# A change to a kernel

A Trainium2 kernel in raw Bass. Each change is traced through the code before it is run; then its result is given, and at the end why.

## The inputs

From the reference program:

~~~python
kernel_name = 'mk_gps_d1_gnn_r8_f9cb1d'
~~~

The reference program's inputs, by name, type and shape:

~~~text
x: float32 [1250, 1024]
src: int32 [40000]
dst: int32 [40000]
L0_gnn_W: float32 [1024, 1024]
L0_gnn_b: float32 [1024]
L0_mix_Wq: float32 [1024, 1024]
L0_mix_bq: float32 [1024]
L0_mix_Wk: float32 [1024, 1024]
L0_mix_bk: float32 [1024]
L0_mix_Wv: float32 [1024, 1024]
L0_mix_bv: float32 [1024]
L0_mix_Wo: float32 [1024, 1024]
L0_mix_bo: float32 [1024]
L0_ffn_clip_x: float32 [1]
L0_ffn_clip_down: float32 [1]
L0_ffn_w_gate: float32 [352, 1024]
L0_ffn_w_up: float32 [352, 1024]
L0_ffn_w_down: float32 [1024, 352]
~~~

## The kernel

This version passes the check below. Parts that the changes do not touch are left out, as marked.

~~~python
from contextlib import ExitStack
import concourse.bass as bass
from concourse import mybir
ALU = mybir.AluOpType
ACT = mybir.ActivationFunctionType
AX = mybir.AxisListType
F32 = mybir.dt.float32
F16 = mybir.dt.float16
BF16 = mybir.dt.bfloat16
# ... lines 10 to 15 stand in the diff
T = -(-N // P)
LAST = N - (T - 1) * P
NP = T * P
K = D // P
# ... lines 20 to 27 left out
G = 3
# ... lines 29 to 31 left out
FF = 352
FB = -(-FF // P)
FR = [min(P, FF - P * b) for b in range(FB)]
# ... lines 35 to 43 stand in the diff
COUNT_MAX = 2048
ROUNDS = -(-(E + 1) // COUNT_MAX)
assert E == EC * C and CP >= C and T == 10
def gps_layer(nc, x, src, dst, gnn_W, gnn_b, Wq, bq, Wk, bk, Wv, bv, Wo, bo,
              clip_x, clip_down, w_gate, w_up, w_down, out):
    with ExitStack() as ctx:
        def sb(name, shape, dt):
            return ctx.enter_context(nc.sbuf_tensor(name, shape, dt))
        def sems(*names):
            return {n: ctx.enter_context(nc.semaphore(n)) for n in names}
        bank = [ctx.enter_context(nc.psum_tensor(f"bank{i}", [P, HALF], F32)) for i in range(8)]
# ... lines 55 to 66 stand in the diff
            if len(dims) == 2:
                a = a.rearrange("p (a b) -> p a b", b=dims[1])
            if len(dims) == 3:
                a = a.rearrange("p (a b c) -> p a b c", b=dims[1], c=dims[2])
            return a
        slot_at = [2 * SLOT, 3 * SLOT, 0, SLOT]
        w16 = [part(slot_at[i % 4], K, 2, HALF, dt=F16) for i in range(8)]
        XIN = 4 * SLOT
        x_in = [part(XIN + i * D, D) for i in range(2)]
        RAW = XIN + 2 * D
        w_raw = [part(0 if i == 1 else RAW, K, HALF) for i in range(8)]
        QT = RAW + SLOT
# ... lines 79 to 84 left out
        XT = QT + T * D
# ... lines 86 to 93 left out
        x2 = part(QT - D, T, D)
# ... lines 95 to 97 left out
        raw = [part(i * D, D) for i in range(2)]
        at = 2 * D
# ... lines 100 to 103 left out
        d_row = part(at, D)
        at += D
        ones_m = part(at, P)
        diag = part(at + P, 4, P)
        assert at + 5 * P <= 2 * SLOT
        C0 = XT
        H0 = 2 * SLOT
# ... lines 111 to 123 stand in the diff
        base_row = sb("base_row", [1, CP], I32)
        iota_w = sb("iota_w", [P, G, WC], BF16)
        iota_p = sb("iota_p", [P, P], BF16)
        hot_dst_mem = sb("hot_dst", [P, D], BF16)
        hot_dst = hot_dst_mem[:, 0:2 * G * WC].rearrange("p (i g w) -> p i g w", i=2, g=G)
        raw16 = [part(XT + 2 * SLOT + T * P, D, dt=BF16), hot_dst_mem[:, :]]
        hot_src = sb("hot_src", [P, 2, G, P], BF16)
        src_col = sb("src_col", [P, 2, G], F32)
# ... lines 132 to 149 stand in the diff
        ones_r = sb("ones_r", [1, P], F32)
        S = sems("consts", "pool_step", "edges_in", "bias_in", "x_in0", "x_in1", "dve_step",
                 *[f"w_in{i}_{c}" for i in range(8) for c in range(2)], "ln_step", "var_ready", "rstd_ready", "edges_ready",
                 "edges_T", "columns", "scratch_set", "ln_done", "xT_full", "xT_hi", "xT_lo", "w_hi", "w_lo", "kv_full", "kv_evac",
                 "k_relu", "kv_done", "q_full", "q_relu", "q_hi", "q_lo", "g_full", "h_hi", "h_lo", "hot_dst_ready",
                 "hot_src_ready", "adj_mm", "adj_added", "counts_set")
        SE = sems("e_hot", "e_mm")
        SM = sems("wo_in0", "wo_in1", "gb_in", "bo_in", "kvs", "sources", "deg_full", "deg_ready", "dinv", "prod_full",
                  "m_hi", "m_lo", "max_col", "max_T")
# ... lines 159 to 174 stand in the diff
            with eng.Fori(2, T // 2 - 1) as t2:
                for par in range(2):
                    tile(0, 2 * t2 + par, par, t2)
# ... lines 178 to 185 left out
        def kv_halves(h, t, groups):
            half = 0 if isinstance(t, int) and (h, t) == (0, 2) else len(groups) // 2
# ... lines 188 to 193 left out
        def q_groups(c, q, j):
            n = Q_GROUPS[c] // 8
            extra = Q_GROUPS[c] % 8 // 4
            first = T * KV_GROUPS + (T - 2) * LATE_GROUPS + sum(Q_GROUPS[:c]) + q * (Q_GROUPS[c] // 2)
# ... lines 198 to 218 stand in the diff
        y_bank = bank[0:2] + bank[6:8] + bank[2:6]
        block = ctx.enter_context(nc.Block())
        @block.sync
        def _(sp):
            halves = [(w, h) for h, ws in ((0, (Wk, Wv)), (1, (Wk, Wv)), (0, (Wq,)), (1, (Wq,)), (0, (gnn_W,)), (1, (gnn_W,)))
                      for w in ws]
            def load_w(i):
                w, h = halves[i]
                for c in range(2):
                    if i >= 2:
                        sp.wait_ge(S["w_lo"], c + 1 if i == 2 else 2 * i - 1 + c)
# ... lines 230 to 261 left out
            sp.wait_ge(SM["deg_full"], 1)
            sp.wait_ge(SM["max_col"], 1)
            load_wo(0)
            sp.wait_ge(S["g_full"], T)
            load_wo(1)
            sp.wait_ge(SM["prod_full"], PAIRS)
            sp.dma_start(gb_b, gnn_b.rearrange("(a n) -> a n", a=1).broadcast_to([P, D])).then_inc(SM["gb_in"], 16)
            sp.dma_start(x_t[0], x[0:P, :]).then_inc(SB["xb_in0"], 16)
            sp.dma_start(x_t[1], x[P:2 * P, :]).then_inc(SB["xb_in1"], 16)
            sp.wait_ge(SM["prod_full"], 2 * PAIRS)
            sp.dma_start(bo_b, bo.rearrange("(a n) -> a n", a=1).broadcast_to([P, D])).then_inc(SM["bo_in"], 16)
            def load_piece(i):
                kind, a, b = pieces[i]
# ... lines 275 to 305 stand in the diff
                sp.dma_start(out[bass.ds(P * t, rows), :],
                             x2[0:rows, bass.ds(t, 1), :].rearrange("p a d -> p (a d)")).then_inc(SC["stored"], 16)
            with sp.Fori(0, T - 1) as t:
                store_out(t, P)
            store_out(T - 1, LAST)
            sp.wait_ge(SC["stored"], 16 * T)
        @block.gpsimd
        def _(pool):
            pool.memset(ident[:, :], 0.0).then_inc(S["pool_step"], 1)
# ... lines 315 to 341 left out
            def tile(h, t, par, t2):
                if h == 0 and not (isinstance(t, int) and t >= T - 2):
                    inverse_deviation(t + 2)
                for g, i in kv_groups(h, t, par):
                    after_group(g, i)
# ... lines 347 to 353 left out
            pool.tensor_tensor(dinv, dinv, half_neg, ALU.pow).then_inc(SM["dinv"], 1)
            pool.wait_ge(SM["dinv"], 1)
            pool.tensor_scalar(dinv_up, dinv, H_UP / (X_UP * W_UP), None, ALU.mult).then_inc(SM["dinv"], 1)
            pool.tensor_scalar(dinv_down, dinv, 1.0 / H_UP, None, ALU.mult).then_inc(SM["dinv"], 1)
            pool.wait_ge(SM["bo_in"], 16)
            def tile_b(t, par, t2):
# ... lines 360 to 375 stand in the diff
                pe.wait_ge(S["ln_done"], t + 1)
                for j in range(2):
                    if not (isinstance(t, int) and t == 0):
# ... lines 379 to 408 left out
            def kv_product(h, t, par):
                s = T * h + t
                fixed = isinstance(t, int)
                rows = LAST if fixed and t == T - 1 else P
# ... lines 413 to 439 left out
            def tile(h, t, par, t2):
                s = T * h + t
                fixed = isinstance(t, int)
                beside_k, beside_v = kv_halves(h, t, kv_groups(h, t, par))
                pe.wait_ge(S["kv_evac"], 2 * s - 1)
                node_unit(2 * h, t, proj[0], S["kv_full"], beside_k, fresh_x=(h == 0), fresh_w=(h == 1 and fixed and t == 0))
                if fixed and s == 2:
                    kv_product(0, 0, 0)
                if fixed and t == 0:
                    kv_product(0, T - 1, 1)
                else:
                    kv_product(h, t - 1, 1 - par)
                if h == 0 and not (fixed and t == T - 1):
                    if fixed and t == 2:
                        pe.wait_ge(S["columns"], 5)
                    transposes(t + 1, 1 - par)
                pe.wait_ge(S["kv_evac"], 2 * s)
                node_unit(2 * h + 1, t, proj[1], S["kv_full"], beside_v, fresh_w=(h == 1 and fixed and t == 0))
# ... lines 458 to 526 left out
            def piece(i):
# ... lines 528 to 542 left out
                last.then_inc(SF["wT_full"], 1)
                if kind == "down":
                    for k in range(2):
                        kk = a + k
                        pe.wait_ge(SF["diag"], kk + 1)
                        pe.matmul(kv_acc[kk // 4][:, (kk % 4) * P:(kk % 4 + 1) * P], ones_m, diag[:, kk % 4, :],
# ... lines 549 to 557 stand in the diff
                        last = pe.matmul(agg[n][:, :], a_t[par][:, s, :], h16[:, s, b * D + n * HALF:b * D + (n + 1) * HALF],
                                         start=(fresh and s == 0 and b == 0), stop=(s == T - 1 and b == 1),
                                         skip_group_check=True)
# ... lines 561 to 567 stand in the diff
                    with pe.Fori(0, ROUNDS - 1) as r:
                        pe.wait_ge(SB["a_more"], t * (ROUNDS - 1) + r + 1)
                        aggregate(0, False)
                        aggregate(1, False).then_inc(SB["a_more_used"], 1)
# ... lines 572 to 578 stand in the diff
                    for k in range(K):
                        for a, b in ((0, 0), (0, 1), (1, 0)):
                            q_k = qT[:, bass.ds(t, 1), a * K + k, :].rearrange("p a n -> p (a n)")
                            last = pe.matmul(proj[n][:, :], q_k, m16[b][:, k, n * HALF:(n + 1) * HALF],
# ... lines 583 to 595 stand in the diff
                if t >= 2:
                    pe.wait_ge(SC["qT_moved"], t - 1)
                for k in range(K):
                    last = pe.transpose(o[:, k * P:(k + 1) * P], q16[t % 2][:, k * P:(k + 1) * P], ident16[:, :])
                last.then_inc(SC["qT_full"], 1)
            def gate_up(u):
# ... lines 602 to 608 stand in the diff
                for m in range(2):
                    for k in range(K):
                        last = pe.matmul(pair[m][0:n, 0:w], wguT[:, 2 * k + m, b * P:b * P + n],
                                         xqT[:, k, c0:c0 + w], start=(k == 0), stop=(k == K - 1))
                    last.then_inc(SC["gate_full"], 1)
# ... lines 614 to 624 stand in the diff
                    for b in range(FB):
                        r = FR[b]
                        last = pe.matmul(y_bank[2 * (t % 4) + n][:, :], hq[0:r, b, t * P:(t + 1) * P],
                                         wdT[0:r, b, n * HALF:(n + 1) * HALF], start=(b == 0), stop=(b == FB - 1))
                    last.then_inc(SC["y_full"], 1)
        @block.scalar
        def _(act):
            def xT_high(t):
                for j in range(2):
                    act.wait_ge(S["xT_full"], 2 * t + j + 1)
                    act.wait_ge(S["consts"], 1)
                    act.activation(xT[:, 4 * j:4 * j + 4, bass.ds(t * P, P)], tp[j][:, :].rearrange("p (k n) -> p k n", n=P),
                                   ACT.Copy, scale=X_UP).then_inc(S["xT_hi"], 1)
            def weight_high(i, c):
# ... lines 639 to 643 left out
                act.activation(w16[i][:, 4 * c:4 * c + 4, 0, :], w_raw[i][:, 4 * c:4 * c + 4, :], ACT.Copy,
                               scale=W_UP).then_inc(S["w_hi"], 1)
# ... lines 646 to 657 left out
            def tile(h, t, par, t2):
                fixed = isinstance(t, int)
                i = weights_beside(h, t)
                relu_k(T * h + t, par)
                if h == 0 and not (fixed and t == T - 1):
                    xT_high(t + 1)
                if i:
                    weight_high(i, 0)
                    weight_high(i, 1)
# ... lines 667 to 680 left out
            for h in range(2):
                with act.Fori(0, T // 2) as t2:
                    for par in range(2):
# ... lines 684 to 686 left out
                        act.activation(h16[:, bass.ds(t, 1), h * HALF:(h + 1) * HALF].rearrange("p a n -> p (a n)"),
                                       proj[par][:, :], ACT.Copy, scale=dinv_up[:, bass.ds(t, 1)]).then_inc(S["h_hi"], 1)
            for i in range(2 * PAIRS):
                n, p = i // PAIRS, i % PAIRS
                act.wait_ge(SM["prod_full"], i + 1)
                act.activation(m16[0][:, p, n * HALF:(n + 1) * HALF], m_bank[i % 4][:, :], ACT.Copy).then_inc(SM["m_hi"], 1)
            act.wait_ge(SC["c_step"], 1)
            def piece16(i):
                rows, columns = (FR[pieces[i][2]], D) if pieces[i][0] == "gu" else (P, 2 * FF)
# ... lines 696 to 703 stand in the diff
                    piece16(i + 1)
                act.wait_ge(SF["wT_full"], i + 1)
                o = tp[i % 2][:, :].bitcast(BF16).rearrange("p (k n) -> p k n", n=P)
                if kind == "gu":
                    n = FR[b]
                    act.activation(wguT.rearrange("p (k m) f -> p k m f", m=2)[:, :, a, b * P:b * P + n], o[:, :, 0:n],
                                   ACT.Copy).then_inc(SF["wT_moved"], 1)
                else:
                    for j0, j1 in ((0, FB - 1), (FB - 1, FB)):
                        n = FR[j0]
                        act.activation(wdT[0:n, j0:j1, a * P:(a + 2) * P],
                                       o[0:n, 2 * j0:2 * j1, :].rearrange("p (j k) n -> p j (k n)", k=2),
                                       ACT.Copy).then_inc(SF["wT_moved"], 1)
# ... lines 717 to 727 stand in the diff
                act.activation(xqT[:, :, t * P:(t + 1) * P],
                               tp[t % 2][:, :].bitcast(BF16).rearrange("p (k n) -> p k n", n=P),
                               ACT.Copy).then_inc(SC["qT_moved"], 1)
                if t in AFFINE_AFTER:
                    affine(AFFINE_AFTER[t])
            def silu(u):
                c, b = UNIT[u]
# ... lines 735 to 741 stand in the diff
                               scale=gus[0:n, b:b + 1]).then_inc(SC["silu"], 1)
# ... lines 743 to 757 stand in the diff
            def step(ins):
                steps[0] += 1
                ins.then_inc(S["dve_step"], 1)
                dve.wait_ge(S["dve_step"], steps[0])
            def deviation(n, par, n2):
                x_n = x_in[par]
                dve.wait_ge(S[f"x_in{par}"], 16 * n2 + 16)
                for h in range(2):
                    dve.bn_stats(stats[:, h, :], x_n[:, h * HALF:(h + 1) * HALF]).then_inc(S["ln_step"], 1)
                dve.drain()
                dve.bn_aggr(mv, stats[:, :, :].rearrange("p a b -> p (a b)")).then_inc(S["ln_step"], 1)
                dve.wait_ge(S["ln_step"], 3 * n + 3)
                dve.tensor_scalar(var_eps, mv[:, 1:2], EPS, None, ALU.add).then_inc(S["var_ready"], 1)
# ... lines 771 to 787 left out
            def kv_evac(h, t, j, par):
# ... lines 789 to 799 left out
                dve.scalar_tensor_tensor(o[par], acc[:, :], 1.0 / (X_UP * W_UP), b[:, h * HALF:(h + 1) * HALF],
                                         ALU.mult, ALU.add).then_inc(S["kv_evac"], 1)
# ... lines 802 to 808 stand in the diff
            step(dve.memset(loT[:, C:], 0.0))
            step(dve.memset(base_row[:, C:], 0))
            dve.nop().then_inc(SC["c_step"], 1)
            dve.nop().then_inc(S["q_lo"], 2)
            dve.nop().then_inc(SB["a_more_used"], 1)
# ... lines 814 to 850 left out
            dve.tensor_copy(loT[0:EC, 0:C], agg[1][0:EC, 0:C]).then_inc(S["columns"], 1)
            dve.tensor_copy(keyT[0:EC, 0:C], agg[0][0:EC, 0:C]).then_inc(S["columns"], 1)
            dve.tensor_copy(bq_c[:, :], tp[0][:, C:C + K]).then_inc(S["columns"], 1)
            dve.tensor_reduce(flags[:, 0:1], tp[1][0:1, 0:C], AX.X, ALU.max).then_inc(S["columns"], 1)
# ... lines 855 to 858 left out
            def count(g, i):
# ... lines 860 to 863 left out
                for k in range(G):
                    c, at = g * G + k, starts[k]
# ... lines 866 to 873 left out
            def tile(h, t, par, t2):
                fixed = isinstance(t, int)
                beside_k, beside_v = kv_halves(h, t, kv_groups(h, t, par))
                i = weights_beside(h, t)
                ahead = h == 0 and not (fixed and t >= T - 2)
                if ahead:
                    deviation(t + 2, par, t2 + 1)
                for g in beside_k[:-1]:
                    count(*g)
                if ahead:
                    normalise(t + 2, par)
                kv_evac(h, t, 0, par)
                for g in beside_k[-1:]:
                    count(*g)
                if h == 0 and not (fixed and t == T - 1):
                    xT_low(t + 1)
                if i:
                    weight_low(i, 0)
                for g in beside_v[:-1]:
                    count(*g)
                kv_evac(h, t, 1, par)
                count(*beside_v[-1])
                if i:
                    weight_low(i, 1)
# ... lines 898 to 919 left out
            with dve.If(span >= W):
                with dve.Fori(1, WINDOWS) as k:
# ... lines 922 to 925 left out
                    with dve.Fori(0, C) as c:
# ... lines 927 to 930 left out
                        at = dve.value_load(base_row[0:1, bass.ds(c, 1)], min_val=0, max_val=N * T)
# ... lines 932 to 937 left out
            for j in range(4):
                dve.tensor_reduce(sources[:, j * NS:(j + 1) * NS], by_node[:, j * NS:(j + 1) * NS, :], AX.X,
                                  ALU.add).then_inc(S["dve_step"], 1)
# ... lines 941 to 943 left out
            dve.nop().then_inc(SM["sources"], 1)
            step(dve.tensor_reduce(m_col, sources, AX.X, ALU.max))
            dve.nop().then_inc(SM["max_col"], 1)
            dve.wait_ge(SM["deg_full"], 1)
            dve.tensor_scalar(dinv, agg[0][:, 0:T], 1.0, None, ALU.max).then_inc(SM["deg_ready"], 1)
# ... lines 949 to 956 stand in the diff
                acc = kv_acc[b][:, :].rearrange("p (q n) -> p q n", n=P)
                for h in range(2):
                    r = slice(h * DH, (h + 1) * DH)
                    dve.tensor_scalar(kvs[r, 4 * b:4 * b + 4, r], acc[r, :, r], M_UP / (N * DH), None,
                                      ALU.mult).then_inc(SM["kvs"], 1)
            def counts_tile(t):
                return counts[:, bass.ds(t * P * T, P * T)].rearrange("p (n s) -> p s n", s=T)
            def a_tile(t, par):
                dve.tensor_scalar(a_t[par], counts_tile(t), float(COUNT_MAX), None, ALU.min).then_inc(SB["a_ready"], 1)
            for h in range(2):
                with dve.Fori(0, T // 2) as t2:
                    for par in range(2):
# ... lines 969 to 972 left out
                        dve.scalar_tensor_tensor(low, proj[par][:, :], dinv_up[:, bass.ds(t, 1)], high, ALU.mult,
                                                 ALU.subtract).then_inc(S["h_lo"], 1)
            for i in range(2 * PAIRS):
# ... lines 976 to 978 left out
                dve.tensor_tensor(m16[1][:, p, s], m_bank[i % 4][:, :], m16[0][:, p, s], ALU.subtract).then_inc(SM["m_lo"], 1)
                if i == 1:
                    a_tile(0, 0)
            dve.wait_ge(SM["prod_full"], 2 * PAIRS)
            step(dve.memset(ones_m, 1.0))
# ... lines 984 to 1016 stand in the diff
                beside(0)
                with dve.If(most > COUNT_MAX):
                    with dve.Fori(0, ROUNDS - 1) as r:
                        dve.wait_ge(SB["agg_full"], 2 * t + 2)
                        dve.wait_ge(SB["a_more_used"], t * (ROUNDS - 1) + r + 1)
                        dve.tensor_scalar(counts_tile(t), counts_tile(t), float(-COUNT_MAX), 0.0, ALU.add, ALU.max)
                        dve.drain()
                        dve.tensor_scalar(a_t[par], counts_tile(t), float(COUNT_MAX), None, ALU.min).then_inc(SB["a_more"], 1)
                    dve.wait_ge(SB["a_more_used"], (t + 1) * (ROUNDS - 1) + 1)
                    dve.memset(stats[:, 0, 0:1], 0.0)
                beside(1)
                dve.wait_ge(SB["x_bias"], t + 1)
                for n in range(2):
                    s = slice(n * HALF, (n + 1) * HALF)
                    dve.wait_ge(SB["agg_full"], 2 * t + n + 1)
                    dve.scalar_tensor_tensor(agg[n][:, :], agg[n][:, :], dinv_down[:, bass.ds(t, 1)], gb_b[:, s],
                                             ALU.mult, ALU.add)
                    dve.drain()
                    dve.scalar_tensor_tensor(x_t[par][:, s], agg[n][:, :], 0.0, x_t[par][:, s], ALU.max,
                                             ALU.add).then_inc(SB["agg_moved"], 1)
                for n in range(2):
                    s = slice(n * HALF, (n + 1) * HALF)
                    beside(2 + n)
                    dve.drain()
                    dve.wait_ge(SB["mix_full"], 2 * t + n + 1)
                    dve.scalar_tensor_tensor(row_x2[:, s], proj[n][:, :], 1.0 / M_UP, x_t[par][:, s], ALU.mult,
# ... lines 1043 to 1101 stand in the diff
                                         gus[0:n, FB + b:FB + b + 1], sg[0:n, u % 2, 0:w], ALU.mult,
                                         ALU.mult).then_inc(SC["up_moved"], 1)
                if u > 0:
                    h_max(u - 1)
                if u == len(UNIT) - 1:
                    h_max(u)
# ... lines 1108 to 1139 stand in the diff
def kernel(**inputs):
# ... lines 1141 to 1147 stand in the diff
        arrays[f"in_{name}"] = a
        args.append(nc.dram_tensor(f"in_{name}", a.shape, mybir.dt.from_np(a.dtype), kind="ExternalInput").ap())
    out = nc.dram_tensor("out_x", (N, D), F32, kind="ExternalOutput").ap()
# ... lines 1151 to 1153 left out
~~~

## The check

Each version is built for the chip and then run in the instruction-level simulator with its race detector on. The run must end, and the outputs must be finite and agree with the reference within bounds. A version can fail by a data race, a semaphore race, a deadlock, NaN or inf, wrong values, a read of memory that it has not written, or a refusal by the build. The simulator fills memory that was never written with NaN and refuses most reads of bytes that still belong to an earlier tile.

## Change 1, to the kernel above

~~~diff
--- before.py
+++ after.py
@@ -10,6 +10,7 @@
 I32 = mybir.dt.int32
 U32 = mybir.dt.uint32
 U16 = mybir.dt.uint16
+I8 = mybir.dt.int8
 P = 128
 HALF = 512
 N, D = 1250, 1024
@@ -35,9 +36,9 @@
 QMAX = 127.0
 MAGIC = 1.5 * 2.0 ** 23
 EPS = 1e-5
-Y_DVE = 320
+Y_DVE = [304] * (T - 1) + [560]
 EB = [(0, P), (P, P), (2 * P, C - 2 * P)]
-NCH = [(256 * c, 256) for c in range(5)]
+NCH = [(0, 256), (256, 512), (768, 256), (1024, N - 1024)]
 QCH = [(0, 4), (4, 3), (7, 3)]
 X_UP = W_UP = 2.0 ** 8
 M_UP, H_UP = 2.0 ** 8, 2.0 ** 4
@@ -55,12 +56,13 @@
         proj, kv_acc, tp, agg = bank[0:2], bank[2:4], bank[4:6], bank[6:8]
         m_bank = tp + proj
         SLOT = K * HALF
-        mem = sb("mem", [P, 8 * SLOT + 11 * D], F32)
+        EXTRA = 8 * SLOT + 11 * D
+        mem = sb("mem", [P, EXTRA + 2 * P + 1024 + 2 * D // 4 + FB * NP // 4], F32)
         def part(at, *dims, dt=F32):
             size = 1
             for d in dims:
                 size *= d
-            words = size * (2 if dt in (F16, BF16) else 4) // 4
+            words = size * {F16: 2, BF16: 2, I8: 1}.get(dt, 4) // 4
             a = mem[:, at:at + words]
             if dt != F32:
                 a = a.bitcast(dt)
@@ -111,13 +113,19 @@
         xqT = part(C0, K, NP, dt=BF16)
         C0 += K * NP // 2
         sg = part(C0, 2, HALF)
-        q_c = [part(C0 + D + i * D, D) for i in range(2)] + [part(RAW + i * D, D) for i in range(2)]
         q16 = [part(C0 + 3 * D + i * D // 2, D, dt=BF16) for i in range(2)]
         assert C0 + 4 * D <= XT + T * D
         hT = part(H0, FB, NP)
         hq = part(H0 + FB * NP, FB, NP, dt=BF16)
         y_t = [part(H0 + FB * NP * 3 // 2 + i * D, D) for i in range(4)]
         assert FB * NP * 3 // 2 + 4 * D <= T * D
+        max_diag = part(EXTRA, 2, P)
+        at = EXTRA + 2 * P
+        q8 = [part(at + i * D // 4, D, dt=I8) for i in range(4)]
+        at += D
+        raw8 = [part(at + i * D // 4, D, dt=I8) for i in range(2)]
+        at += 2 * D // 4
+        h8 = part(at, FB, NP, dt=I8)
         counts = sb("counts", [P, NP * T], U16)
         keyT = sb("keyT", [P, CP + 2 * G], F32)
         loT = sb("loT", [P, CP + 2 * G], F32)
@@ -132,18 +140,19 @@
         ident = sb("ident", [P, P], F32)
         ident16 = sb("ident16", [P, P], BF16)
         stats = sb("stats", [P, 2, 6], F32)
-        cols = sb("cols", [P, 192], F32)
+        cols = sb("cols", [P, 256], F32)
         col_at = [0]
         def col(n=1):
             col_at[0] += n
             return cols[:, col_at[0] - n:col_at[0]]
         mv, var_eps, exponent, rstd = col(2), col(), col(), col()
+        mvs, ln, xn = col(2 * T), col(2 * T), col(2 * T)
         half_neg, dinv, dinv_up, dinv_down = col(T), col(T), col(T), col(T)
-        ln_mean, ln_rstd, mx, m_col, ones, neg_magic, magic = col(T), col(T), col(T), col(), col(), col(), col()
-        s_x, rs_x, s_d, rs_d = col(), col(), col(), col()
-        xn_scale, xn_shift, x_top, x_low, x_ends = col(T), col(T), col(2), col(2), col(2)
+        ln_rstd, ln_shift, xn_scale, xn_shift = ln[:, 0:T], ln[:, T:2 * T], xn[:, 0:T], xn[:, T:2 * T]
+        mx, m_col, ones, s_d, rs_d, max_inv = col(T), col(), col(), col(), col(), col()
+        x_ends, x_dev, dev = col(4), col(4), col()
         e_min, e_span = col(4), col(4)
-        wsc, wrc, gus, mh = col(2 * FB + K), col(2 * FB + K), col(2 * FB), col(15)
+        wsc, wrc, gus, mh = col(2 * FB + K), col(2 * FB + K), col(2 * FB), col(FB * len(NCH))
         bq_c = sb("bq_c", [P, K], F32)
         clip = sb("clip", [P, 8], F32)
         flags = sb("flags", [1, 2], I32)
@@ -159,16 +168,11 @@
         SB = sems("xb_in0", "xb_in1", "x_bias", "a_ready", "mix_full", "agg_full", "mix_moved", "agg_moved",
                   "b_var", "b_rstd", "b_max", "a_more", "a_more_used")
         SF = sems("raw_in0", "raw_in1", "wq_ready", "w16_ready", "wT_full", "wT_moved", "diag", "drow_full")
-        SC = sems("clip_in", "c_step", "m_ready", "m_all", "exp", "h_max", "h_scaled", "d_row", "h_pad", "xn_columns", "affine", "q_ready", "qT_full",
+        SC = sems("clip_in", "c_step", "m_prev", "m_ready", "m_all", "exp", "silu_table", "h_max", "h_rs", "h_8", "d_row", "gus", "xn_columns", "affine", "q_ready", "qT_full",
                   "qT_moved", "gate_full", "silu", "up_moved", "h_rounded", "hq", "y_full", "y_moved", "y_ready0", "y_ready1", "stored")
-        def over_tiles(eng, tile):
-            tile(0, 0, 0)
-            tile(1, 1, 0)
-            with eng.Fori(1, T // 2 - 1) as t2:
-                for par in range(2):
-                    tile(2 * t2 + par, par, t2)
-            tile(T - 2, 0, T // 2 - 1)
-            tile(T - 1, 1, T // 2 - 1)
+        def over_tiles(tile):
+            for t in range(T):
+                tile(t, t % 2, t // 2)
         def kv_tiles(eng, tile):
             for t in (2, 3):
                 tile(0, t, t % 2, t // 2)
@@ -198,21 +202,17 @@
             at = j * n + j // 2 * extra
             return [(first + at + i, (at + i) % 2) for i in range(n + extra * (j % 2))]
         pieces = [("gu", m, b) for m in range(2) for b in range(FB)] + [("down", k, 0) for k in range(0, K, 2)]
-        slots = [(0, 2), (0, 3), (1, 0), (1, 2), (1, 3), (T - 2, 0), (T - 2, 2), (T - 2, 3), (T - 1, 1), (T - 1, 2)]
-        pe_slots = [(0, 3), (1, 0), (1, 1), (1, 3), (T - 2, 0), (T - 2, 1), (T - 2, 3), (T - 1, 0), (T - 1, 2), (T - 1, 3)]
+        slots = [(t, 2) for t in range(6)] + [(6, 0), (6, 3), (7, 2), (8, 2)]
+        pe_slots = [(t + 1, 1) for t in range(6)] + [(6, 3), (7, 1), (8, 1), (9, 1)]
         moves_of = [1 if kind == "gu" else 2 for kind, _, _ in pieces]
         UNIT = [(c, b) for c in range(len(NCH)) for b in range(FB)]
-        HQ_PARTS = [(0, P), (P, 3 * P), (4 * P, 4 * P), (8 * P, 2 * P)]
+        HQ_PARTS = [(0, P), (P, P), (2 * P, 2 * P), (4 * P, 3 * P), (7 * P, 3 * P)]
         WEIGHTS_AFTER = {(1, K - 1): ((6, 0), (6, 1)), (2, 1): ((7, 0),), (2, 2): ((7, 1),)}
         LOWS_AFTER = {(1, K - 1): ((6, 0),), (2, 0): ((6, 1),), (2, 1): ((7, 0),), (2, 2): ((7, 1),)}
         Q = [("q", t) for t in range(T)]
         U = [("u", u) for u in range(len(UNIT))]
-        PE_FFN = Q[:2]
-        for c in range(4):
-            PE_FFN = PE_FFN + U[3 * c:3 * c + 1] + Q[2 * c + 2:2 * c + 3] + U[3 * c + 1:3 * c + 2] + Q[2 * c + 3:2 * c + 4] + U[3 * c + 2:3 * c + 3]
-        PE_FFN = PE_FFN + U[12:]
-        ACT_FFN = PE_FFN
-        DVE_FFN = Q[:4] + U[:2] + Q[4:5] + U[2:4] + Q[5:6] + U[4:5] + Q[6:7] + U[5:7] + Q[7:8] + U[7:8] + Q[8:9] + U[8:10] + Q[9:] + U[10:]
+        PE_FFN = Q[:2] + U[:1] + Q[2:4] + U[1:2] + Q[4:5] + U[2:3] + Q[5:6] + U[3:4] + Q[6:7] + U[4:5] + Q[7:8] + U[5:7] + Q[8:9] + U[7:8] + Q[9:] + U[8:]
+        DVE_FFN = Q[:4] + U[:1] + Q[4:5] + U[1:2] + Q[5:6] + U[2:3] + Q[6:7] + U[3:4] + Q[7:8] + U[4:5] + Q[8:9] + U[5:6] + Q[9:] + U[6:]
         AFFINE_AFTER = {0: 5, 2: 7, 4: 9}
         def weights_beside(h, t):
             return {(0, T - 2): 2, (0, T - 1): 3, (1, 0): 4, (1, 1): 5}.get((h, t)) if isinstance(t, int) else None
@@ -275,31 +275,20 @@
                 if i < 2:
                     sp.wait_ge(SM["prod_full"], 2 * PAIRS)
                 else:
-                    sp.wait_ge(SF["w16_ready"], i - 1)
+                    sp.wait_ge(SF["wq_ready"], i - 1)
                 if kind == "gu":
                     sp.dma_start(raw[i % 2][0:FR[b], :], (w_gate, w_up)[a][b * P:b * P + FR[b], :]).then_inc(SF[f"raw_in{i % 2}"], 16)
                 else:
                     sp.dma_start(raw[i % 2][:, 0:2 * FF].rearrange("p (k i) -> p k i", i=FF),
                                  w_down[a * P:(a + 2) * P, :].rearrange("(k p) i -> p k i", p=P)).then_inc(SF[f"raw_in{i % 2}"], 16)
-            LOADS = {0: range(2, 4), 1: range(4, 7), T - 2: range(7, 10)}
             load_piece(0)
             load_piece(1)
-            def tile(t, par, t2):
-                fixed = isinstance(t, int)
-                if fixed and t in LOADS:
-                    for i in LOADS[t]:
-                        load_piece(i)
-                if not (fixed and t >= T - 2):
-                    sp.wait_ge(SB["b_max"], t + 1)
-                    rows = LAST if fixed and t == T - 3 else P
-                    sp.dma_start(x_t[par][0:rows, :], x[bass.ds(P * t + 2 * P, rows), :]).then_inc(SB[f"xb_in{par}"], 16)
-            tile(0, 0, 0)
-            tile(1, 1, 0)
-            with sp.Fori(1, T // 2 - 2) as t2:
-                for par in range(2):
-                    tile(2 * t2 + par, par, t2)
-            for t in range(T - 4, T):
-                tile(t, t % 2, t // 2)
+            for t in range(T - 2):
+                for i in {6: (8, 9), 7: ()}.get(t, (t + 2,)):
+                    load_piece(i)
+                sp.wait_ge(SB["b_max"], t + 1)
+                rows = LAST if t == T - 3 else P
+                sp.dma_start(x_t[t % 2][0:rows, :], x[P * (t + 2):P * (t + 2) + rows, :]).then_inc(SB[f"xb_in{t % 2}"], 16)
             def store_out(t, rows):
                 for n in range(2):
                     sp.wait_ge(SC[f"y_ready{n}"], t + 1)
@@ -360,16 +349,13 @@
                 pool.wait_ge(SB[f"xb_in{par}"], 16 * t2 + 16)
                 pool.tensor_tensor(x_t[par], x_t[par], bo_b, ALU.add).then_inc(SB["x_bias"], 1)
                 pool.wait_ge(SB["b_var"], t + 1)
-                pool.tensor_tensor(rstd, var_eps, exponent, ALU.pow).then_inc(SB["b_rstd"], 1)
-            over_tiles(pool, tile_b)
-            pool.wait_ge(SB["agg_full"], 2 * T)
-            pool.wait_ge(SB["b_rstd"], T)
-            pool.memset(hT[96:P, FB - 1, :], 0.0).then_inc(SC["h_pad"], 1)
+                pool.tensor_tensor(ln_rstd[:, t:t + 1], var_eps, exponent, ALU.pow).then_inc(SB["b_rstd"], 1)
+            over_tiles(tile_b)
             for t in range(T):
+                s = slice(Y_DVE[t], D)
                 pool.wait_ge(SC["y_moved"], 2 * t + 2)
                 pool.wait_ge(S["consts"], 3)
-                pool.tensor_tensor(x2[:, t, Y_DVE:D], x2[:, t, Y_DVE:D], y_t[t % 4][:, Y_DVE:D],
-                                   ALU.add).then_inc(SC["y_ready1"], 1)
+                pool.tensor_tensor(x2[:, t, s], x2[:, t, s], y_t[t % 4][:, s], ALU.add).then_inc(SC["y_ready1"], 1)
         @block.tensor
         def _(pe):
             def transposes(t, par):
@@ -549,9 +535,8 @@
                                   start=(kk % 4 == 0), stop=True, skip_group_check=True).then_inc(SF["drow_full"], 1)
             agg_matmuls = [(s, b) for s in range(T) for b in range(2)]
             def tile_b(t, par, t2):
-                fixed = isinstance(t, int)
                 def beside(product):
-                    if fixed and (t, product) in pe_slots:
+                    if (t, product) in pe_slots:
                         piece(pe_slots.index((t, product)))
                 def aggregate(n, fresh):
                     for s, b in agg_matmuls:
@@ -561,7 +546,7 @@
                     return last
                 pe.wait_ge(SB["a_ready"], t + 1)
                 for n in range(2):
-                    if not (fixed and t == 0):
+                    if t > 0:
                         pe.wait_ge(SB["agg_moved"], 2 * t - 1 + n)
                     aggregate(n, True).then_inc(SB["agg_full"], 1)
                 with pe.If(most > COUNT_MAX):
@@ -572,7 +557,7 @@
                 beside(0)
                 beside(1)
                 for n in range(2):
-                    if fixed and t == 0:
+                    if t == 0:
                         pe.wait_ge(SM["m_lo"], 2 * PAIRS)
                     else:
                         pe.wait_ge(SB["mix_moved"], 2 * t - 1 + n)
@@ -583,13 +568,16 @@
                                              start=(k == 0 and a == b), stop=(k == K - 1 and a == 1))
                     last.then_inc(SB["mix_full"], 1)
                     beside(2 + n)
+                    if (t, n) == (T - 1, 0):
+                        pe.wait_ge(SC["d_row"], 2)
+                        pe.wait_ge(SC["m_prev"], 1)
+                        pe.matmul(bank[2][:, 0:P], ones_m, max_diag[:, 0, :], start=True, stop=True)
             pe.wait_ge(SM["max_col"], 2)
             most = pe.value_load(flags[0:1, 1:2], min_val=0, max_val=E + 1)
-            over_tiles(pe, tile_b)
-            def broadcast(i):
-                pe.wait_ge(SC["m_ready"], i + 1)
-                pe.matmul(bank[6][:, 0:P], ones_m, diag[:, 0, :], start=True, stop=True).then_inc(SC["m_all"], 1)
-            broadcast(0)
+            over_tiles(tile_b)
+            pe.wait_ge(SC["m_ready"], 1)
+            pe.matmul(bank[2][:, P:P + LAST], ones_m[0:LAST, :], max_diag[0:LAST, 1, 0:LAST], start=True,
+                      stop=True).then_inc(SC["m_all"], 1)
             def xq_tile(t):
                 o = tp[t % 2][:, :].bitcast(BF16)
                 pe.wait_ge(SC["q_ready"], t + 1)
@@ -602,7 +590,7 @@
                 c, b = UNIT[u]
                 (c0, w), n = NCH[c], FR[b]
                 pair = (bank[0:2], bank[6:8])[u % 2]
-                pe.wait_ge(SC["qT_moved"], (c0 + w) // P)
+                pe.wait_ge(SC["qT_moved"], -(-(c0 + w) // P))
                 if u >= 2:
                     pe.wait_ge(SC["silu"], u - 1)
                     pe.wait_ge(SC["up_moved"], u - 1)
@@ -614,11 +602,11 @@
             pe.wait_ge(SF["wT_moved"], sum(moves_of))
             for what, i in PE_FFN:
                 xq_tile(i) if what == "q" else gate_up(i)
-            broadcast(1)
-            pe.wait_ge(SC["d_row"], 2)
+            pe.wait_ge(SC["m_ready"], 2)
+            pe.matmul(bank[2][:, 0:P], ones_m, max_diag[:, 0, :], start=True, stop=True).then_inc(SC["m_all"], 1)
             for t in range(T):
-                if t in (0, 1, 4, 8):
-                    pe.wait_ge(SC["hq"], {0: 1, 1: 2, 4: 3, 8: 4}[t])
+                if t in (0, 1, 2, 4, 7):
+                    pe.wait_ge(SC["hq"], {0: 1, 1: 2, 2: 3, 4: 4, 7: 5}[t])
                 for n in range(2):
                     if t >= 4:
                         pe.wait_ge(SC["y_moved"], 2 * t + n - 7)
@@ -696,8 +684,8 @@
                 act.wait_ge(SF["wq_ready"], i + 1)
                 if i >= 2:
                     act.wait_ge(SF["wT_full"], i - 1)
-                act.activation(raw16[i % 2][0:rows, 0:columns], raw[i % 2][0:rows, 0:columns], ACT.Identity,
-                               bias=neg_magic[0:rows]).then_inc(SF["w16_ready"], 1)
+                act.activation(raw16[i % 2][0:rows, 0:columns], raw8[i % 2][0:rows, 0:columns],
+                               ACT.Copy).then_inc(SF["w16_ready"], 1)
             piece16(0)
             for i, (kind, a, b) in enumerate(pieces):
                 if i + 1 < len(pieces):
@@ -717,11 +705,11 @@
             act.wait_ge(SF["drow_full"], K)
             for j in range(2):
                 act.activation(d_row[:, j * HALF:(j + 1) * HALF], kv_acc[j][:, :], ACT.Copy).then_inc(SC["d_row"], 1)
-            act.activation(clip[:, 7:8], clip[:, 6:7], ACT.Silu)
+            act.activation(clip[:, 7:8], clip[:, 6:7], ACT.Silu).then_inc(SC["silu_table"], 1)
             def affine(t):
                 if t >= 4:
                     act.wait_ge(SC["q_ready"], t - 3)
-                act.activation(q_c[t % 4], x2[:, t, :], ACT.Identity, bias=xn_shift[:, t:t + 1],
+                act.activation(q8[t % 4], x2[:, t, :], ACT.Identity, bias=xn_shift[:, t:t + 1],
                                scale=xn_scale[:, t:t + 1]).then_inc(SC["affine"], 1)
             def xq_tile(t):
                 act.wait_ge(SC["qT_full"], t + 1)
@@ -735,7 +723,7 @@
                 w, n = NCH[c][1], FR[b]
                 act.wait_ge(SC["gate_full"], 2 * u + 1)
                 if u == 0:
-                    act.wait_ge(SC["xn_columns"], 2)
+                    act.wait_ge(SC["gus"], 1)
                 if u >= 2:
                     act.wait_ge(SC["up_moved"], u - 1)
                 act.activation(sg[0:n, u % 2, 0:w], (bank[0], bank[6])[u % 2][0:n, 0:w], ACT.Silu,
@@ -743,15 +731,13 @@
             act.wait_ge(SC["xn_columns"], 1)
             affine(1)
             affine(3)
-            for what, i in ACT_FFN:
+            for what, i in PE_FFN:
                 xq_tile(i) if what == "q" else silu(i)
-            for i, (c0, w) in enumerate(HQ_PARTS):
-                a = hT[:, :, c0:c0 + w]
-                if i > 0:
-                    act.wait_ge(SC["exp"], 2)
-                    act.activation(a, a, ACT.Identity, bias=magic, scale=rs_d).then_inc(SC["h_scaled"], 1)
-                act.wait_ge(SC["h_rounded"], i + 1)
-                act.activation(hq[:, :, c0:c0 + w], a, ACT.Identity, bias=neg_magic).then_inc(SC["hq"], 1)
+            act.wait_ge(SC["h_rs"], 1)
+            for i, (c0, w) in enumerate(HQ_PARTS[1:]):
+                act.activation(h8[:, :, c0:c0 + w], hT[:, :, c0:c0 + w], ACT.Copy, scale=rs_d).then_inc(SC["h_8"], 1)
+                act.wait_ge(SC["h_8"], i + 1)
+                act.activation(hq[:, :, c0:c0 + w], h8[:, :, c0:c0 + w], ACT.Copy).then_inc(SC["hq"], 1)
         @block.vector
         def _(dve):
             steps = [0]
@@ -802,7 +788,7 @@
             for e in (e_dst, e_src):
                 dve.memset(e[EB[2][1]:P, 2, :], 0.0).then_inc(S["scratch_set"], 1)
             step(dve.memset(cols[:, :], 0.0))
-            for c, value in ((neg_magic, -MAGIC), (magic, MAGIC), (clip[:, 6:7], 0.0), (ones, 1.0), (exponent, -0.5), (half_neg, -0.5)):
+            for c, value in ((ones, 1.0), (exponent, -0.5), (half_neg, -0.5)):
                 step(dve.memset(c, value))
             step(dve.memset(ones_r[:, :], 1.0))
             step(dve.memset(keyT[:, C:], -1.0))
@@ -949,8 +935,8 @@
             dve.wait_ge(SM["max_T"], 1)
             dve.tensor_reduce(flags[:, 1:2], agg[1][0:1, 0:P], AX.X, ALU.max).then_inc(SM["max_col"], 1)
             dve.wait_ge(SC["exp"], 1)
-            step(dve.tensor_scalar(clip[:, 4:6], clip[:, 2:4], 1.0, QMAX, ALU.add, ALU.mult))
-            step(dve.reciprocal(clip[:, 4:6], clip[:, 4:6]))
+            step(dve.tensor_scalar(clip[:, 6:8], clip[:, 2:4], 1.0, QMAX, ALU.add, ALU.mult))
+            step(dve.reciprocal(clip[:, 4:6], clip[:, 6:8]))
             step(dve.memset(kvs, 0.0))
             dve.wait_ge(S["kv_done"], 2 * T)
             for b in range(2):
@@ -984,33 +970,33 @@
             dve.wait_ge(SM["gb_in"], 16)
             dve.wait_ge(SM["max_col"], 2)
             most = dve.value_load(flags[0:1, 1:2], min_val=0, max_val=E + 1)
-            def weight_scale(i, w, n):
+            def weight_scale(i, w, w8, n):
                 step(dve.tensor_reduce(wsc[0:n, i:i + 1], w, AX.X, ALU.max, apply_absolute_value=True))
                 step(dve.tensor_scalar(wsc[0:n, i:i + 1], wsc[0:n, i:i + 1], 1.0 / QMAX, None, ALU.mult))
                 step(dve.reciprocal(wrc[0:n, i:i + 1], wsc[0:n, i:i + 1]))
-                step(dve.tensor_scalar(w, w, wrc[0:n, i:i + 1], MAGIC, ALU.mult, ALU.add))
-                step(dve.tensor_scalar(w, w, MAGIC + QMAX, MAGIC - QMAX - 1.0, ALU.min, ALU.max))
+                step(dve.tensor_scalar(w8, w, wrc[0:n, i:i + 1], None, ALU.mult))
             def piece(i):
                 kind, a, b = pieces[i]
                 dve.wait_ge(SF[f"raw_in{i % 2}"], 16 * (i // 2 + 1))
+                if i >= 2:
+                    dve.wait_ge(SF["w16_ready"], i - 1)
                 if kind == "gu":
-                    weight_scale(FB * a + b, raw[i % 2][0:FR[b], :], FR[b])
+                    weight_scale(FB * a + b, raw[i % 2][0:FR[b], :], raw8[i % 2][0:FR[b], :], FR[b])
                 else:
                     for k in range(2):
                         kk = a + k
-                        weight_scale(2 * FB + kk, raw[i % 2][:, k * FF:(k + 1) * FF], P)
+                        weight_scale(2 * FB + kk, raw[i % 2][:, k * FF:(k + 1) * FF], raw8[i % 2][:, k * FF:(k + 1) * FF], P)
                         if kk >= 4:
                             dve.wait_ge(SF["drow_full"], kk - 3)
                         dve.tensor_scalar(diag[:, kk % 4, :], ident[:, :], wsc[:, 2 * FB + kk:2 * FB + kk + 1], None,
                                           ALU.mult).then_inc(SF["diag"], 1)
                 dve.nop().then_inc(SF["wq_ready"], 1)
             def tile_b(t, par, t2):
-                fixed = isinstance(t, int)
-                last_tile = fixed and t == T - 1
+                last_tile = t == T - 1
                 rows = LAST if last_tile else P
                 row_x2 = x2[:, bass.ds(t, 1), :].rearrange("p a d -> p (a d)")
                 def beside(product):
-                    if fixed and (t, product) in slots:
+                    if (t, product) in slots:
                         piece(slots.index((t, product)))
                 if not last_tile:
                     a_tile(t + 1, 1 - par)
@@ -1043,59 +1029,59 @@
                                              ALU.add).then_inc(SB["mix_moved"], 1)
                     dve.drain()
                     dve.bn_stats(stats[:, n, :], row_x2[:, s])
-                    for top, op in ((x_top, ALU.max), (x_low, ALU.min)):
-                        dve.tensor_reduce(top[0:rows, n:n + 1], row_x2[0:rows, s], AX.X, op)
+                    for end, op in ((n, ALU.max), (2 + n, ALU.min)):
+                        dve.tensor_reduce(x_ends[0:rows, end:end + 1], row_x2[0:rows, s], AX.X, op)
                 dve.drain()
-                dve.bn_aggr(mv, stats[:, :, :].rearrange("p a b -> p (a b)"))
+                mean, var = [mvs[:, 2 * t + i:2 * t + i + 1] for i in range(2)]
+                dve.bn_aggr(mvs[:, 2 * t:2 * t + 2], stats[:, :, :].rearrange("p a b -> p (a b)"))
                 dve.drain()
-                dve.tensor_scalar(var_eps, mv[:, 1:2], EPS, None, ALU.add).then_inc(SB["b_var"], 1)
-                dve.tensor_tensor(x_ends[:, 0:1], x_top[:, 0:1], x_top[:, 1:2], ALU.max)
-                dve.tensor_tensor(x_ends[:, 1:2], x_low[:, 0:1], x_low[:, 1:2], ALU.min)
-                dve.tensor_copy(ln_mean[:, bass.ds(t, 1)], mv[:, 0:1])
+                dve.tensor_scalar(var_eps, var, EPS, None, ALU.add).then_inc(SB["b_var"], 1)
+                dve.tensor_scalar(x_dev, x_ends, mean, None, ALU.subtract)
+                dve.drain()
+                dve.tensor_reduce(dev, x_dev, AX.X, ALU.max, apply_absolute_value=True)
                 dve.drain()
                 dve.wait_ge(SB["b_rstd"], t + 1)
-                dve.tensor_scalar(x_ends, x_ends, mv[:, 0:1], rstd, ALU.subtract, ALU.mult)
-                dve.tensor_copy(ln_rstd[:, bass.ds(t, 1)], rstd)
-                dve.drain()
-                dve.tensor_reduce(mx[0:rows, bass.ds(t, 1)], x_ends[0:rows, :], AX.X, ALU.max,
-                                  apply_absolute_value=True).then_inc(SB["b_max"], 1)
-            over_tiles(dve, tile_b)
-            def scale(i, columns, dst, rdst):
-                step(dve.tensor_reduce(m_col, columns, AX.X, ALU.max))
-                if i == 0:
-                    dve.wait_ge(SF["drow_full"], K)
-                dve.tensor_scalar(diag[:, 0, :], ident[:, :], m_col, None, ALU.mult).then_inc(SC["m_ready"], 1)
+                if last_tile:
+                    dve.tensor_scalar(max_diag[0:LAST, 1, 0:LAST], ident[0:LAST, 0:LAST], dev[0:LAST], ln_rstd[0:LAST, t:t + 1],
+                                      ALU.mult, ALU.mult).then_inc(SC["m_ready"], 1)
+                else:
+                    dve.tensor_tensor(mx[:, t:t + 1], dev, ln_rstd[:, t:t + 1], ALU.mult)
+                dve.scalar_tensor_tensor(ln_shift[:, t:t + 1], mean, -1.0, ln_rstd[:, t:t + 1], ALU.mult,
+                                         ALU.mult).then_inc(SB["b_max"], 1)
+                if t == T - 2:
+                    dve.drain()
+                    step(dve.tensor_reduce(m_col, mx[:, 0:T - 1], AX.X, ALU.max))
+                    dve.tensor_scalar(max_diag[:, 0, :], ident[:, :], m_col, None, ALU.mult).then_inc(SC["m_prev"], 1)
+            over_tiles(tile_b)
+            def broadcast_max(i, columns):
                 dve.wait_ge(SC["m_all"], i + 1)
-                step(dve.tensor_reduce(dst, bank[6][:, 0:P], AX.X, ALU.max))
-                step(dve.tensor_tensor(dst, dst, clip[:, 4 + i:5 + i], ALU.mult))
-                step(dve.reciprocal(rdst, dst))
+                step(dve.tensor_reduce(m_col, bank[2][:, 0:columns], AX.X, ALU.max))
+                step(dve.reciprocal(max_inv, m_col))
             dve.wait_ge(SB["b_max"], T)
-            scale(0, mx, s_x, rs_x)
-            step(dve.tensor_scalar(xn_scale, ln_rstd, rs_x, None, ALU.mult))
-            step(dve.scalar_tensor_tensor(xn_shift, ln_mean, -1.0, xn_scale, ALU.mult, ALU.mult))
+            broadcast_max(0, P + LAST)
+            step(dve.tensor_scalar(xn, ln, max_inv, clip[:, 6:7], ALU.mult, ALU.mult))
             dve.nop().then_inc(SC["xn_columns"], 1)
             def xq_tile(t):
-                q = q_c[t % 4]
                 if t % 2 == 0:
-                    step(dve.tensor_scalar(q, x2[:, t, :], xn_scale[:, t:t + 1], xn_shift[:, t:t + 1], ALU.mult, ALU.add))
+                    step(dve.tensor_scalar(q8[t % 4], x2[:, t, :], xn_scale[:, t:t + 1], xn_shift[:, t:t + 1], ALU.mult, ALU.add))
                 else:
                     dve.wait_ge(SC["affine"], t // 2 + 1)
-                step(dve.tensor_scalar(q, q, MAGIC, MAGIC + QMAX, ALU.add, ALU.min))
                 if t >= 2:
                     dve.wait_ge(SC["qT_full"], t - 1)
-                dve.tensor_scalar(q16[t % 2], q, MAGIC - QMAX - 1.0, -MAGIC, ALU.max, ALU.add).then_inc(SC["q_ready"], 1)
+                dve.tensor_copy(q16[t % 2], q8[t % 4]).then_inc(SC["q_ready"], 1)
             xq_tile(0)
-            dve.tensor_scalar(gus, wsc[:, 0:2 * FB], s_x, None, ALU.mult).then_inc(SC["xn_columns"], 1)
-            dve.wait_ge(SC["h_pad"], 1)
+            dve.tensor_scalar(gus, wsc[:, 0:2 * FB], m_col, clip[:, 4:5], ALU.mult, ALU.mult).then_inc(SC["gus"], 1)
             def h_max(u):
                 c, b = UNIT[u]
                 (c0, w), n = NCH[c], FR[b]
                 dve.wait_ge(SC["up_moved"], u + 1)
-                dve.tensor_reduce(mh[0:n, u:u + 1], hT[0:n, b, c0:min(c0 + w, N)], AX.X, ALU.max,
+                dve.tensor_reduce(mh[0:n, u:u + 1], hT[0:n, b, c0:c0 + w], AX.X, ALU.max,
                                   apply_absolute_value=True).then_inc(SC["h_max"], 1)
             def up(u):
                 c, b = UNIT[u]
                 (c0, w), n = NCH[c], FR[b]
+                if u == 0:
+                    dve.wait_ge(SC["gus"], 1)
                 dve.wait_ge(SC["gate_full"], 2 * u + 2)
                 dve.wait_ge(SC["silu"], u + 1)
                 dve.scalar_tensor_tensor(hT[0:n, b, c0:c0 + w], (bank[1], bank[7])[u % 2][0:n, 0:w],
@@ -1108,32 +1094,25 @@
             for what, i in DVE_FFN[1:]:
                 xq_tile(i) if what == "q" else up(i)
             dve.wait_ge(SC["h_max"], len(UNIT))
-            scale(1, mh, s_d, rs_d)
-            dve.nop().then_inc(SC["exp"], 1)
-            def h_part(i):
-                c0, w = HQ_PARTS[i]
-                a = hT[:, :, c0:c0 + w]
-                if i == 0:
-                    step(dve.tensor_scalar(a, a, rs_d, MAGIC, ALU.mult, ALU.add))
-                else:
-                    dve.wait_ge(SC["h_scaled"], i)
-                dve.tensor_scalar(a, a, MAGIC + QMAX, MAGIC - QMAX - 1.0, ALU.min, ALU.max).then_inc(SC["h_rounded"], 1)
-            def y_tile(t):
+            step(dve.tensor_reduce(m_col, mh, AX.X, ALU.max))
+            dve.tensor_scalar(max_diag[:, 0, :], ident[:, :], m_col, None, ALU.mult).then_inc(SC["m_ready"], 1)
+            broadcast_max(1, P)
+            dve.tensor_scalar(h8[:, :, 0:P], hT[:, :, 0:P], max_inv, clip[:, 7:8], ALU.mult, ALU.mult)
+            dve.tensor_tensor(rs_d, max_inv, clip[:, 7:8], ALU.mult).then_inc(SC["h_rs"], 1)
+            dve.tensor_tensor(s_d, m_col, clip[:, 5:6], ALU.mult)
+            dve.drain()
+            dve.tensor_copy(hq[:, :, 0:P], h8[:, :, 0:P]).then_inc(SC["hq"], 1)
+            for t in range(T):
+                s = slice(0, Y_DVE[t])
                 if t >= 4:
                     dve.wait_ge(SC["y_ready1"], t - 3)
                 for n in range(2):
-                    s = slice(n * HALF, (n + 1) * HALF)
+                    half = slice(n * HALF, (n + 1) * HALF)
                     dve.wait_ge(SC["y_full"], 2 * t + n + 1)
-                    dve.scalar_tensor_tensor(y_t[t % 4][:, s], y_bank[2 * (t % 4) + n][:, :], s_d, d_row[:, s], ALU.mult,
+                    dve.scalar_tensor_tensor(y_t[t % 4][:, half], y_bank[2 * (t % 4) + n][:, :], s_d, d_row[:, half], ALU.mult,
                                              ALU.mult).then_inc(SC["y_moved"], 1)
-                dve.wait_ge(SC["y_moved"], 2 * t + 1)
-                dve.tensor_tensor(x2[:, t, 0:Y_DVE], x2[:, t, 0:Y_DVE], y_t[t % 4][:, 0:Y_DVE], ALU.add).then_inc(SC["y_ready0"], 1)
-            h_part(0)
-            h_part(1)
-            for t in range(T):
-                y_tile(t)
-                if t < 2:
-                    h_part(2 + t)
+                dve.wait_ge(SC["y_moved"], 2 * t + (1 if Y_DVE[t] <= HALF else 2))
+                dve.tensor_tensor(x2[:, t, s], x2[:, t, s], y_t[t % 4][:, s], ALU.add).then_inc(SC["y_ready0"], 1)
 _INS = ['x', 'src', 'dst', 'L0_gnn_W', 'L0_gnn_b', 'L0_mix_Wq', 'L0_mix_bq', 'L0_mix_Wk', 'L0_mix_bk', 'L0_mix_Wv',
         'L0_mix_bv', 'L0_mix_Wo', 'L0_mix_bo', 'L0_ffn_clip_x', 'L0_ffn_clip_down', 'L0_ffn_w_gate', 'L0_ffn_w_up',
         'L0_ffn_w_down']
@@ -1141,7 +1120,7 @@
     import numpy as np
     import concourse.bacc as bacc
     from concourse.bass_utils import run_bass_kernel_spmd
-    nc = bacc.Bacc("TRN2", target_bir_lowering=False, num_devices=1)
+    nc = bacc.Bacc("TRN2", target_bir_lowering=False, num_devices=1, dynamic_dma_scratch_size=1024)
     arrays, args = {}, []
     for name in _INS:
         a = np.ascontiguousarray(inputs[name])
~~~

### Trace

1. Inventory, in the diff's order.
   - I8 is added, `Y_DVE` becomes a list, and `NCH` becomes four chunks ending at N.
   - `mem` grows by `max_diag`, `q8`, `raw8` and `h8`; `q_c` goes.
   - `cols` grows to 256 with new columns.
   - New semaphores: `m_prev`, `silu_table`, `h_rs`, `h_8`, `gus`.
   - `over_tiles` is unrolled; `slots`, `pe_slots`, `HQ_PARTS` and the FFN orders change.
   - SP loads follow `wq_ready`.
   - Pool writes `ln_rstd` directly, and its `hT` pad memset is removed.
   - PE broadcasts maxima through `bank[2]`.
   - ACT reads `raw8`, writes `q8`, `h8` and `hq`, and increments `silu_table`.
   - DVE rewrites the weight scale, layer norm tail, x quantisation, h quantisation and y loop.
   - The DMA scratch is set to 1024.

2. Space. EXTRA is 8·4096 + 11·1024 = 44032 words. The additions are 256 + 1024 + 512 + 960 = 2752 words, equal to the parts carved. That is 11008 bytes, plus 256 for `cols`. Setting the scratch to 1024 instead of the 16 KiB carveout frees more than 11264 bytes if the argument counts bytes per partition. Columns: 5 + 60 + 40 + 15 + 9 + 8 + 28 + 6 + 12 = 183, below 256.

3. Weight pieces: can the new slots deadlock? DVE piece 0 runs at (0,2) and PE piece 0 at (1,1). Middle: DVE piece 6 at (6,0) waits `w16_ready` 5, meaning ACT `piece16(4)`, which needs `wT_full` 3, and PE piece 3 ran at (4,1). DVE piece 7 at (6,3) needs `w16_ready` 6 and raw piece 7, which SP loads at its t=5 after `wq_ready` 6. Piece 8 at (7,2) waits `drow_full` 2, produced by PE piece 6 at (6,3). Piece 9 at (8,2) waits 4, produced by PE piece 7 at (7,1). PE piece 9 is at (9,1), before the mix. No cycle. `raw` may be reloaded after `wq_ready`, since only DVE now reads it and its `step` waits for completion.

4. Broadcast in `bank[2]`. At (9,0) PE waits `d_row` 2, so ACT has left `kv_acc`; that needs `drow_full` 8, supplied by piece 9 already issued. `m_prev` comes from DVE tile 8. The second matmul writes columns 128..225 with start=True. As the Trainium skill's PSUM page states, the flag clears bits and not data, so columns 0..127 survive. DVE reads after `m_all` 1, and matmuls complete in program order. The rewrite for h waits `m_ready` 2, after DVE's read. Closed.

5. Layer norm tail. `mvs` is written by `bn_aggr`, then a drain, then `var_eps` and `x_dev`; another drain precedes the `dev` reduction, and another precedes its use. Pool's `ln_rstd` is guarded by `b_rstd` t+1. For the last tile only 98 rows enter `max_diag`. `b_max` now sits on `ln_shift`, after the last use of the tile's data. This holds.

6. FFN order. `U[3]` needs `qT_moved` 6, and Q0..Q5 precede it on PE. `U[6]` needs 8, and Q0..Q7 precede it. `U[9]` needs 10, since −(−1250//128) is 10. On ACT, `affine(9)` after Q4 waits `q_ready` 6, which DVE reaches at Q5 after U1; `silu(1)` is already issued by then. DVE Q9 needs `qT_full` 8, and PE does Q7 before U5. No cycle.

7. Removed pad memset: are `hT[96:128, 2, :]` and columns 1250..1279 unwritten when `h8` is computed? Those bytes lie at words from 2·SLOT, where `h16` was earlier, a 2-byte float buffer. A pair of finite 2-byte floats read as F32 has no all-ones exponent, so the garbage is finite. PE reads only `hq[0:r]`, and the last store takes 98 rows. Nothing here reaches an output.

8. `clip[:, 7:8]`. DVE now computes `clip[:, 6:8]` as 127(1+e) for x and down, and h quantisation later uses `clip[:, 7:8]`. Yet ACT still runs `act.activation(clip[:, 7:8], clip[:, 6:7], ACT.Silu)` after `drow_full`. Silu of a value above 127 is that value, so column 7 becomes the x factor, while `s_d` still uses `clip[:, 5:6]` for down. If the two clips differ, the FFN term is scaled wrongly; if equal, nothing changes. The inputs are not printed, so this is possible and not certain. `silu_table` is incremented and no printed line waits on it, though DVE's waits on `silu` follow that ACT instruction in ACT's queue.

9. `SC["hq"]`: who increments it now? DVE issues `dve.tensor_copy(hq[:, :, 0:P], h8[:, :, 0:P]).then_inc(SC["hq"], 1)`. ACT, for `HQ_PARTS[1:]`, issues four activations into `hq`, each with `.then_inc(SC["hq"], 1)`. PE waits 1, 2, 3, 4, 5 at t = 0, 1, 2, 4, 7, taking value 1 to mean part 0 from DVE.

10. Is ACT's first increment ordered after DVE's? ACT waits `h_rs` 1, its own `h_8`, then increments. DVE raises `h_rs` on the `rs_d` instruction, and only afterwards runs `s_d`, the drain and the `hq` copy. ACT never waits on `hq`, and DVE's copy waits for nothing from ACT. So once `h_rs` is 1 the two increments are concurrent. PE's wait for 1 can be met by ACT's part 1 alone while `hq[:, :, 0:128]` is still being written, and PE then reads columns 0..127. Likewise a wait for 2 can be met by ACT's first two parts. ACT needs two activations and DVE a few short instructions, so the usual timing favours DVE; the engines are unsynchronised, so timing does not order them. Before the change every `hq` increment came from ACT, in queue order.

11. Remaining y loop. `Y_DVE[9]` = 560 exceeds 512, and the wait becomes `y_moved` 2t+2, covering both halves. Pool's slice starts at the same column after the same count. `s_d` is separated from its use by the drain. These close.

12. Weighing. The shared `hq` counter, with concurrent increments from DVE and ACT, is a semaphore race by structure, and the detector should meet it at PE's wait for 1 before any output is compared. The clobbered `clip[:, 7:8]` is the second candidate and would show as wrong values only if the two clip inputs differ. Float to int8 rounding and saturation is not stated by the Trainium skill. The forecast is a semaphore race on `hq`.

Verdict before the run: it fails with a semaphore race (chance of passing: 13 in 100).

### Result

The version failed with a semaphore race.

~~~text
SemaphoreRace: Activation (I-7009) increments semaphore 210:hq from 1 to 2 and is not ordered after PE (I-6388)'s wait for it >= 1, which can be met by DVE (I-10754) (incremented it to 1) and also by this update: on hardware the wait may pass after either.
~~~

## Trying a fix

Steps 9 and 10 name it: on 210:hq, Activation I-7009 (1 to 2) is unordered with PE I-6388's wait >= 1, met by DVE I-10754. Part 0 needs its own semaphore; `h_rounded` is free. Step 8's Silu overwrite of `clip[:, 7:8]` is mended too, with a scratch column.

~~~diff
--- before.py
+++ after.py
@@ -151,5 +151,5 @@
         ln_rstd, ln_shift, xn_scale, xn_shift = ln[:, 0:T], ln[:, T:2 * T], xn[:, 0:T], xn[:, T:2 * T]
         mx, m_col, ones, s_d, rs_d, max_inv = col(T), col(), col(), col(), col(), col()
-        x_ends, x_dev, dev = col(4), col(4), col()
+        x_ends, x_dev, dev, silu_out = col(4), col(4), col(), col()
         e_min, e_span = col(4), col(4)
         wsc, wrc, gus, mh = col(2 * FB + K), col(2 * FB + K), col(2 * FB), col(FB * len(NCH))
@@ -606,6 +606,8 @@
             pe.matmul(bank[2][:, 0:P], ones_m, max_diag[:, 0, :], start=True, stop=True).then_inc(SC["m_all"], 1)
             for t in range(T):
-                if t in (0, 1, 2, 4, 7):
-                    pe.wait_ge(SC["hq"], {0: 1, 1: 2, 2: 3, 4: 4, 7: 5}[t])
+                if t == 0:
+                    pe.wait_ge(SC["h_rounded"], 1)
+                if t in (1, 2, 4, 7):
+                    pe.wait_ge(SC["hq"], {1: 1, 2: 2, 4: 3, 7: 4}[t])
                 for n in range(2):
                     if t >= 4:
@@ -706,5 +708,5 @@
             for j in range(2):
                 act.activation(d_row[:, j * HALF:(j + 1) * HALF], kv_acc[j][:, :], ACT.Copy).then_inc(SC["d_row"], 1)
-            act.activation(clip[:, 7:8], clip[:, 6:7], ACT.Silu).then_inc(SC["silu_table"], 1)
+            act.activation(silu_out, clip[:, 6:7], ACT.Silu).then_inc(SC["silu_table"], 1)
             def affine(t):
                 if t >= 4:
@@ -1102,5 +1104,5 @@
             dve.tensor_tensor(s_d, m_col, clip[:, 5:6], ALU.mult)
             dve.drain()
-            dve.tensor_copy(hq[:, :, 0:P], h8[:, :, 0:P]).then_inc(SC["hq"], 1)
+            dve.tensor_copy(hq[:, :, 0:P], h8[:, :, 0:P]).then_inc(SC["h_rounded"], 1)
             for t in range(T):
                 s = slice(0, Y_DVE[t])
~~~

`h_rounded` then has only DVE's increment and `hq` only ACT's four, in queue order, so each PE wait has one possible source. The counts 1 to 4 cover the tiles at 1, 2, 4 and 7. The new column brings the total to 184 of 256, and the down factor survives. What remains is a fault hidden behind the first one: a race in the y loop, or values off through the int8 conversions. Chance of passing: 77 in 100.

The patched version passed the check.

The run confirms that the race on `hq` is gone and no other fault shows; the patched version was not run on a chip. The patch cures the fault and gives up no overlap. The try's "Part 0 needs its own semaphore" is too strict: raising `h_rs` only after DVE's copy has completed would also order the increments, at the cost of overlap. The `silu_out` hunk was not run alone, so the need for it is unproven. That `h_rounded` is free rests on the printed uses that change 1 removed.

## Why change 1 failed

An increment that a wait for at least a count did not count is safe when it is ordered after the wait, or after the increments that the wait counted; here it was neither. The rule follows from how a counting wait works: the value does not tell who raised it. The kernel before the change kept every `hq` increment on ACT, in queue order.

A chip is exposed (not run): the Trainium skill's architecture page says engines run in parallel and synchronise only through semaphores, so PE could read `hq[:, :, 0:P]` before DVE finishes it.

The trace in hindsight. Steps 9 and 10 decided it.

Step 3 is loose on one count: "which needs `wT_full` 3, and PE piece 3 ran at (4,1)". Piece 3 does run there, but the count does not need it: the three `wT_full` increments come from pieces 0, 1 and 2, the last at (3,1). The finding of no cycle stands.

On the second suspicion, in step 8, the failing run reports no compared values, and the patched version sends the Silu result to a column of its own. Whether the two clips differ in this test stays open. Step 2's space sum rested on a guess about the scratch unit; the build was reached and passed, with one more column in use, 184 of 256.

To carry over. When part of a buffer's production moves to another engine while the semaphore stays shared, check for each wait that every increment it does not count is ordered after the wait, or after the increments that it counts. If one is ordered after neither and the wait can also be met by it, the wait does not tell which part is ready.
